# Forward layer: token attention, gated recurrence, mixture of experts

A Trainium2 kernel in raw Bass, and a series of changes to it. Each change is traced through the code, then its result is given.

The kernel runs a layer as a sequence of blocks: attention over token classes, preparation of the recurrent inputs, the recurrence, its output projections, the experts and a final sum. In `recurrent_inputs` the 16 row pairs pass in 8 turns of two slots `s`, and the vector, scalar and tensor engines each run their own `step(t)`, with new work for turn `t` and older work for turn `t - 1`. The vector engine normalises rows into `x1[s]`, the tensor engine transposes them through `ps_x[s]` and projects them into `ps_qk[s]`, `ps[s]` and `ps_vg[s]`, and the scalar engine makes `x1_t[s]`, `sq[s]`, `beta[s]` and `sig[s]`. GpSimd takes inverse roots, and the vector engine writes `tab` and `g_tab`. Semaphores per slot order all of this: each rises by one per turn, and a wait on `START + i + 1` asks for turn `i` while `START + i` asks for the turn before it.

## The inputs

The reference program's inputs, by name, type and shape:

~~~text
x: int32 [32, 128]
L0_tok_emb_W: float32 [256, 64]
L0_tok_emb_b: float32 [256]
L0_tok_Wq: float32 [256, 256]
L0_tok_bq: float32 [256]
L0_tok_Wk: float32 [256, 256]
L0_tok_bk: float32 [256]
L0_tok_Wv: float32 [256, 256]
L0_tok_bv: float32 [256]
L0_tok_Wo: float32 [256, 256]
L0_tok_bo: float32 [256]
L0_attn_Wq: float32 [256, 256]
L0_attn_Wk: float32 [256, 256]
L0_attn_Wv: float32 [256, 256]
L0_attn_Wbeta: float32 [256, 16]
L0_attn_Wg: float32 [256, 256]
L0_attn_Wout: float32 [256, 256]
L0_attn_ln_g: float32 [256]
L0_attn_ln_b: float32 [256]
L0_ffn_gate_w: float32 [32, 256]
L0_ffn_gate_b: float32 [32]
L0_ffn_w1: float32 [32, 257, 1024]
L0_ffn_w2: float32 [32, 1025, 256]
~~~

## The kernel

This version passes the check below. Parts that the changes do not touch are left out, as marked.

~~~python
import concourse.bass as bass
from concourse import mybir
from contextlib import ExitStack
F32 = mybir.dt.float32
I32 = mybir.dt.int32
ALU = mybir.AluOpType
ACT = mybir.ActivationFunctionType
AX = mybir.AxisListType
P = 128
B, T = 32, 128
E, C = 256, 64
H, D = 16, 16
X, HID, TOPK = 32, 1024, 8
KT = E // P
PAIRS = B // 2
HP = H // 2
GB = P // H
QB = P // X
QUADS = B // QB
NPROJ = 4 * E + H
HT = HID // P
EPS = 1e-5
BIG = 1e30
START = 16
class Chain:
    def __init__(self, eng, sem):
        self.eng, self.sem, self.base, self.k, self.i, self.per, self.first = eng, sem, 0, 0, None, 0, 0
    def value(self):
        if self.i is None:
            return self.base + self.k
        return self.i * self.per + (self.base + self.k - self.first * self.per)
    def link(self, ins):
        self.k += 1
        ins.then_inc(self.sem, 1)
        self.eng.wait_ge(self.sem, self.value())
    def enter(self, i, per, first=0):
        self.base, self.k, self.i, self.per, self.first = self.base + self.k, 0, i, per, first
    def leave(self, end):
        assert self.k == self.per, (self.k, self.per)
        self.base, self.k, self.i = self.base + (end - self.first) * self.per, 0, None
def tower(nc, a, out):
    with ExitStack() as life:
        sems = {}
        fresh = []
        def sem(name):
            assert name not in sems, name
            sems[name] = life.enter_context(nc.semaphore(name))
            if "chain" not in name:
                fresh.append(sems[name])
            return sems[name]
        def sb(ctx, name, shape, dt=F32, side=None):
            return ctx.enter_context(nc.sbuf_tensor(name, shape, dt, **({"side": side} if side else {})))
        def pb(ctx, name, width):
            return ctx.enter_context(nc.psum_tensor(name, [P, width], F32))
# ... lines 55 to 59 left out
        m["rec_out"] = nc.dram_tensor("rec_out", [B, E, T], F32, kind="Internal").ap()
        m["exp_out"] = nc.dram_tensor("exp_out", [B, X, E], F32, kind="Internal").ap()
        m["ident"] = sb(life, "ident", [P, P])
        m["mhalf"] = sb(life, "mhalf", [P, 2 * PAIRS])
        for name, shape in (("w_out", [P, KT, E]), ("lng", [P, E]), ("lnb", [P, E]), ("gw", [X, E]), ("gb", [P, 1])):
            m[name] = sb(life, name, shape)
        tables = life.enter_context(ExitStack())
        m["h_tab"] = sb(tables, "h_tab", [P, PAIRS, E], side="right")
        m["g_tab"] = sb(tables, "g_tab", [P, PAIRS, E], side="right")
        m["onehot"] = sb(tables, "onehot", [P, PAIRS, T], side="right")
        m["ao"] = sb(tables, "ao", [P, QB, KT, T], side="right")
        m["gq"] = sb(tables, "gq", [P, 2, E], side="right")
        m["sel"] = sb(tables, "sel", [P, 4, 32], side="right")
        for name, shape in (("cnt", [P, PAIRS]), ("stats6", [P, PAIRS, 6]), ("same_half", [P, P])):
            m[name] = sb(tables, name, shape, side="right")
        with ExitStack() as front:
            token_attention(nc, a, m, sem, lambda n, s, d=F32: sb(front, n, s, d))
        held = life.enter_context(ExitStack())
        m["tab"] = sb(held, "tab", [P, PAIRS, 4, E])
        with ExitStack() as front:
            recurrent_inputs(nc, a, m, sem, lambda n, s, d=F32: sb(front, n, s, d))
        with ExitStack() as mid:
            recurrence(nc, a, m, sem, lambda n, s, d=F32: sb(mid, n, s, d), lambda n, w: pb(mid, n, w))
        held.close()
        for name, shape in (("h2", [P, B, E]), ("picked", [P, QUADS, T]), ("merged", [P, KT, X, B]),
                            ("b1_sb", [X, HID]), ("b2_sb", [X, E])):
            m[name] = sb(life, name, shape)
        weights = life.enter_context(ExitStack())
        m["w1_sb"] = [sb(weights, "w1_sb0", [P, QB, KT, HID])]
# ... lines 89 to 98 left out
        combine(nc, m, sem, out)
def row_statistics(nc, ch, six, mean, var, tmp, eps):
    nc.vector.tensor_tensor(tmp, six[:, :, 1], six[:, :, 4], ALU.subtract)
    nc.vector.tensor_tensor(mean, six[:, :, 1], six[:, :, 4], ALU.add)
    ch.link(nc.vector.tensor_tensor(var, six[:, :, 2], six[:, :, 5], ALU.add))
    nc.vector.scalar_tensor_tensor(tmp, tmp, 0.25, tmp, ALU.mult, ALU.mult)
    nc.vector.tensor_scalar(mean, mean, 0.5, None, ALU.mult)
    ch.link(nc.vector.tensor_scalar(var, var, 1.0 / E, eps, ALU.mult, ALU.add))
    return nc.vector.tensor_tensor(var, var, tmp, ALU.add)
def bcast_rows(vec, parts=P):
    return vec.partition_broadcast(parts)
def token_attention(nc, a, m, sem, sb):
    ident, onehot, h_tab = m["ident"], m["onehot"], m["h_tab"]
    emb_w = sb("emb_w", [P, KT, C])
    emb_bc = sb("emb_bc", [P, KT])
    w_nat = sb("w_nat", [P, 4, KT, E])
    w_t = sb("w_t", [P, 4, KT, E])
    bqk = sb("bqk", [P, 2, KT])
    bv_b, bo_b = sb("bv_b", [P, E]), sb("bo_b", [P, E])
    tok = sb("tok", [P, PAIRS, T], I32)
    cid = sb("cid", [P, 1])
    col_head = sb("col_head", [P, GB])
    row_half = sb("row_half", [P, 2])
    ident64 = sb("ident64", [P, C])
    cnt, stats6, same_half = m["cnt"], m["stats6"], m["same_half"]
    cnt1, absent = sb("cnt1", [P, PAIRS]), sb("absent", [P, PAIRS])
    log_diag = sb("log_diag", [P, PAIRS, C])
    logc = sb("logc", [P, PAIRS, C])
    emb_t = sb("emb_t", [P, KT, P])
    q_t = sb("q_t", [P, KT, P])
    k_t = sb("k_t", [P, KT, C])
    k_heads = sb("k_heads", [P, KT, GB, C])
    v_tab = sb("v_tab", [P, E])
    v_pair = sb("v_pair", [P, HP, 2 * D + 2])
    base = sb("base", [P, E])
    score = sb("score", [P, H, C])
    with ExitStack() as ctx:
        ps = [ctx.enter_context(nc.psum_tensor(f"s_ps{i}", [P, 512], F32)) for i in range(8)]
# ... lines 137 to 144 left out
        def _(sp):
            m["start"](sp)
            for s in range(2):
                src = a["x"].rearrange("(r s) t -> s r t", s=2)[s]
                sp.dma_start(tok[s * C:(s + 1) * C], src.partition_broadcast(C)).then_inc(ld_x, 16)
            for n, w in enumerate(("L0_tok_Wq", "L0_tok_Wk", "L0_tok_Wv", "L0_tok_Wo")):
                sp.dma_start(w_nat[:, n], a[w].rearrange("(k p) i -> p k i", p=P)).then_inc(ld_w, 16)
        @block.scalar
        def _(act):
            act.dma_start(emb_w[:], a["L0_tok_emb_W"].rearrange("(k p) c -> p k c", p=P)).then_inc(ld_e, 16)
            act.dma_start(emb_bc[:], a["L0_tok_emb_b"].rearrange("(k p) -> p k", p=P), allow_slow_non_contiguous=True).then_inc(ld_e, 16)
            act.dma_start(bqk[:, 0], a["L0_tok_bq"].rearrange("(k p) -> p k", p=P), allow_slow_non_contiguous=True).then_inc(ld_e, 16)
            act.dma_start(bqk[:, 1], a["L0_tok_bk"].rearrange("(k p) -> p k", p=P), allow_slow_non_contiguous=True).then_inc(ld_e, 16)
            act.dma_start(bv_b[:], bcast_rows(a["L0_tok_bv"])).then_inc(ld_e, 16)
            act.dma_start(bo_b[:], bcast_rows(a["L0_tok_bo"])).then_inc(ld_e, 16)
            for n in range(4):
                act.wait_ge(w_tp, START + n + 1)
                nc.scalar.copy(w_t[:, n], ps[n][:].rearrange("p (k o) -> p k o", k=KT)).then_inc(w_cp, 1)
            act.wait_ge(c1_ok, START + 1)
            nc.scalar.activation(cnt1[:], cnt1[:], ACT.Ln).then_inc(ln_ok, 1)
            for k in range(KT):
                act.wait_ge(s_mm, START + k + 1)
                nc.scalar.copy(score[:, k * GB:(k + 1) * GB], ps[2 + k][:].rearrange("p (h c) -> p h c", c=C))
            for k in range(2):
                act.wait_ge(c_mm, START + k + 1)
                nc.scalar.copy(logc[:, k * PAIRS // 2:(k + 1) * PAIRS // 2], ps[6 + k][:].rearrange("p (r c) -> p r c", c=C))
        @block.gpsimd
        def _(pool):
            pch = Chain(pool, sem("p_chain0"))
            pch.link(nc.gpsimd.memset(ident[:], 0.0))
            pch.link(nc.gpsimd.affine_select(out=ident[:], in_=ident[:], compare_op=ALU.not_equal, fill=1.0,
                                             base=0, pattern=[[-1, P]], channel_multiplier=1))
            for s in range(2):
                pch.link(nc.gpsimd.iota(cid[s * C:(s + 1) * C], pattern=[[0, 1]], base=0, channel_multiplier=1,
                                        allow_small_or_imprecise_dtypes=True))
            pch.link(nc.gpsimd.memset(m["mhalf"][:], -0.5))
# ... lines 181 to 184 left out
            pch.link(nc.gpsimd.affine_select(out=col_head[:], in_=col_head[:], compare_op=ALU.is_ge, fill=0.0,
                                             base=0, pattern=[[-D, GB]], channel_multiplier=1))
            pch.link(nc.gpsimd.affine_select(out=col_head[:], in_=col_head[:], compare_op=ALU.is_ge, fill=0.0,
                                             base=D - 1, pattern=[[D, GB]], channel_multiplier=-1))
# ... lines 189 to 192 left out
            for s in range(2):
                pch.link(nc.gpsimd.memset(same_half[s * C:(s + 1) * C, s * C:(s + 1) * C], 1.0))
            nc.gpsimd.tensor_tensor(ident64[:], ident[:, 0:C], ident[:, C:P], ALU.add).then_inc(masks, 1)
        @block.vector
        def _(dve):
# ... lines 198 to 207 left out
            ch.link(nc.vector.reduce_sum(cnt[:], onehot[:], AX.X))
            nc.vector.tensor_scalar(cnt1[:], cnt[:], 1.0, None, ALU.max).then_inc(c1_ok, 1)
            nc.vector.tensor_scalar(absent[:], cnt[:], 1.0, 0.0, ALU.subtract, ALU.min)
            dve.wait_ge(q_mm, START + 1)
# ... lines 212 to 218 left out
            for k in range(KT):
                last = nc.vector.tensor_tensor(k_heads[:, k], k_t[:, k].unsqueeze(1).broadcast_to([P, GB, C]),
                                               col_head[:].unsqueeze(2).broadcast_to([P, GB, C]), ALU.mult)
            last.then_inc(k_ok, 1)
            dve.wait_ge(ln_ok, START + 1)
            ch.link(nc.vector.scalar_tensor_tensor(cnt1[:], absent[:], BIG, cnt1[:], ALU.mult, ALU.add))
            nc.vector.tensor_tensor(log_diag[:], ident64[:].unsqueeze(1).broadcast_to([P, PAIRS, C]),
                                    cnt1[:].unsqueeze(2).broadcast_to([P, PAIRS, C]), ALU.mult).then_inc(c_dg, 1)
            dve.wait_ge(e_tp, START + 1)
            ch.link(nc.vector.tensor_tensor(v_tab[:], ps[5][:, 0:E], bv_b[:], ALU.add))
            half = row_half[:].unsqueeze(1)
            nc.vector.tensor_tensor(v_pair[:, :, 0:2 * D].rearrange("p g (s d) -> p g s d", d=D),
                                    v_tab[:].rearrange("p (g s d) -> p g s d", s=2, d=D),
                                    half.unsqueeze(3).broadcast_to([P, HP, 2, D]), ALU.mult)
            ch.link(nc.vector.tensor_copy(v_pair[:, :, 2 * D:], half.broadcast_to([P, HP, 2])))
            ch.link(nc.vector.tensor_tensor(base[:], ps[5][:, E:2 * E], bo_b[:], ALU.add))
        @block.tensor
        def _(pe):
# ... lines 237 to 267 left out
            for k in range(2):
                nc.tensor.matmul(ps[6 + k][:], same_half[:],
                                 log_diag[:, k * PAIRS // 2:(k + 1) * PAIRS // 2].rearrange("p r c -> p (r c)"),
                                 start=True, stop=True).then_inc(c_mm, 1)
    with ExitStack() as ctx:
        def sbx(n, s):
            return ctx.enter_context(nc.sbuf_tensor(n, s, F32))
        logit = [sbx(f"logit{i}", [P, H, C]) for i in range(2)]
        prob = [sbx(f"prob{i}", [P, H * C]) for i in range(2)]
        prob_t = [sbx(f"prob_t{i}", [P, HP, P]) for i in range(2)]
        top = [sbx(f"top{i}", [P, H]) for i in range(2)]
        rden = [sbx(f"rden{i}", [P, HP, 2]) for i in range(2)]
        cx = [sbx(f"cx{i}", [P, E]) for i in range(2)]
        cx_t = [sbx(f"cx_t{i}", [P, KT, P]) for i in range(2)]
        bn = [sbx(f"bn{i}", [P, 6]) for i in range(2)]
        yrow = [sbx(f"yrow{i}", [P, E]) for i in range(2)]
        ps_t = [ctx.enter_context(nc.psum_tensor(f"ps_t{i}", [P, HP * P], F32)) for i in range(2)]
        ps_c = [ctx.enter_context(nc.psum_tensor(f"ps_c{i}", [P, 512], F32)) for i in range(2)]
        ps_y = [ctx.enter_context(nc.psum_tensor(f"ps_y{i}", [P, 512], F32)) for i in range(2)]
        block = ctx.enter_context(nc.Block())
        def par(name):
            return [sem(f"{name}{i}") for i in range(2)]
        lg_ok, ex_ok, pt_mm, pt_ok, cx_mm, cx_ok, ct_mm, ct_ok, y_mm, y_ok = (
            par(n) for n in ("lg_ok", "ex_ok", "pt_mm", "pt_ok", "cx_mm", "cx_ok", "ct_mm", "ct_ok", "y_mm", "y_ok"))
        sc_ok = par("sc_ok")
        TURNS = PAIRS // 2
        @block.sync
        def _(sp):
            m["start"](sp)
        @block.gpsimd
        def _(pool):
            with nc.gpsimd.Fori(0, TURNS) as i:
                for s in range(2):
                    pool.wait_ge(ex_ok[s], START + i)
                    nc.gpsimd.tensor_tensor(logit[s][:], score[:],
                                            logc[:, bass.ds(2 * i + s, 1)].broadcast_to([P, H, C]), ALU.add)\
                        .then_inc(sc_ok[s], 1)
        @block.vector
        def _(dve):
            ch = Chain(dve, sem("v_chain1"))
            def softmax_input(i, s):
                dve.wait_ge(sc_ok[s], START + i + 1)
                ch.link(nc.vector.reduce_max(top[s][:], logit[s][:], AX.X))
                nc.vector.tensor_tensor(logit[s][:], logit[s][:], top[s][:].unsqueeze(2).broadcast_to([P, H, C]),
                                        ALU.subtract).then_inc(lg_ok[s], 1)
            def finish(i, s):
                dve.wait_ge(cx_mm[s], START + i + 1)
                c = ps_c[s][:, 0:HP * (2 * D + 2)].rearrange("p (g n) -> p g n", g=HP)
                ch.link(nc.vector.reciprocal(rden[s][:], c[:, :, 2 * D:]))
                nc.vector.tensor_tensor(cx[s][:].rearrange("p (g s d) -> p g s d", s=2, d=D),
                                        c[:, :, 0:2 * D].rearrange("p g (s d) -> p g s d", d=D),
                                        rden[s][:].unsqueeze(3).broadcast_to([P, HP, 2, D]),
                                        ALU.mult).then_inc(cx_ok[s], 1)
            def output(i, s, r):
                dve.wait_ge(y_mm[s], START + i + 1)
                ch.link(nc.vector.tensor_tensor(yrow[s][:], ps_y[s][:, E:2 * E], base[:], ALU.add))
                ch.link(nc.vector.bn_stats(bn[s][:], yrow[s][:]))
                nc.vector.tensor_copy(stats6[:, bass.ds(r, 1)], bn[s][:].unsqueeze(1))
                nc.vector.tensor_copy(h_tab[:, bass.ds(r, 1)], yrow[s][:].unsqueeze(1)).then_inc(y_ok[s], 1)
            def step(t, new=True, older=True):
                if new:
                    softmax_input(t, 0)
                if older:
                    for s in range(2):
                        finish(t - 2, s)
                if new:
                    softmax_input(t, 1)
                if older:
                    for s in range(2):
                        output(t - 2, s, 2 * (t - 2) + s)
            step(0, older=False)
            step(1, older=False)
            with nc.vector.Fori(2, TURNS) as t:
                ch.enter(t, 2 * 4, 2)
                step(t)
            ch.leave(TURNS)
            step(TURNS, new=False)
            step(TURNS + 1, new=False)
        @block.scalar
        def _(act):
# ... lines 348 to 356 left out
            def copy_context(i, s):
                act.wait_ge(ct_mm[s], START + i + 1)
                act.wait_ge(y_mm[s], START + i)
                nc.scalar.copy(cx_t[s][:].rearrange("p k c -> p (k c)"), ps_y[s][:, 0:E]).then_inc(ct_ok[s], 1)
            def step(t, new=True, old=True, older=True):
                if old:
                    copy_prob(t - 1, 0)
                if new:
                    exponential(t, 0)
                if old:
                    copy_prob(t - 1, 1)
                if older:
                    for s in range(2):
                        copy_context(t - 2, s)
                if new:
                    exponential(t, 1)
# ... lines 373 to 379 left out
        def _(pe):
# ... lines 381 to 394 left out
            def transpose_context(i, s):
                pe.wait_ge(cx_ok[s], START + i + 1)
                pe.wait_ge(y_ok[s], START + i)
                for k in range(KT):
                    last = nc.tensor.transpose(ps_y[s][:, k * P:(k + 1) * P], cx[s][:, k * P:(k + 1) * P], ident[:])
                last.then_inc(ct_mm[s], 1)
            def project(i, s):
                pe.wait_ge(ct_ok[s], START + i + 1)
                for k in range(KT):
                    last = nc.tensor.matmul(ps_y[s][:, E:2 * E], cx_t[s][:, k], w_t[:, 3, k],
                                            start=k == 0, stop=k == KT - 1)
                last.then_inc(y_mm[s], 1)
            def step(t, new=True, old=True):
                for s in range(2):
                    if old:
                        context(t - 1, s)
                    if new:
                        transpose_prob(t, s)
                if old:
                    for s in range(2):
                        transpose_context(t - 1, s)
                    for s in range(2):
                        project(t - 1, s)
            step(0, old=False)
            with nc.tensor.Fori(1, TURNS) as t:
                step(t)
            step(TURNS, new=False)
UN = 8
UNITS = PAIRS * UN
TV = 2 * PAIRS
HB = E // KT // D
IB = 4
UT = 2 * IB * T
def recurrent_inputs(nc, a, m, sem, sb):
    ident, h_tab, g_tab, mhalf = m["ident"], m["h_tab"], m["g_tab"], m["mhalf"]
    cnt, stats6, same_half, tab = m["cnt"], m["stats6"], m["same_half"], m["tab"]
    w_all = sb("w_all", [P, KT, NPROJ])
    wn = sb("wn", [P, PAIRS])
    wm = sb("wm", [P, 2, PAIRS])
    dm = sb("dm", [P, PAIRS])
    ex2 = sb("ex2", [P, PAIRS])
    mean_row, var_row = sb("mean_row", [P, PAIRS]), sb("var_row", [P, PAIRS])
    mean_b = sb("mean_b", [P, PAIRS])
    varb = sb("varb", [P, 2, PAIRS])
    rstd = sb("rstd", [P, 2, PAIRS])
    shift_b = sb("shift_b", [P, PAIRS])
    with ExitStack() as ctx:
        def sbx(n, s):
            return ctx.enter_context(nc.sbuf_tensor(n, s, F32))
        x1 = [sbx(f"x1_{i}", [P, E]) for i in range(2)]
        x1_t = [sbx(f"x1_t{i}", [P, KT, P]) for i in range(2)]
        sq = [sbx(f"sq{i}", [P, 2 * H, D]) for i in range(2)]
        norm2 = [sbx(f"norm2_{i}", [P, 2 * H]) for i in range(2)]
        rnorm = [sbx(f"rnorm{i}", [P, 2 * H]) for i in range(2)]
        beta = [sbx(f"beta{i}", [P, H]) for i in range(2)]
        sig = [sbx(f"sig{i}", [P, E]) for i in range(2)]
        ps = [ctx.enter_context(nc.psum_tensor(f"st_ps{i}", [P, 512], F32)) for i in range(2)]
        ps_x = [ctx.enter_context(nc.psum_tensor(f"ps_x{i}", [P, 512], F32)) for i in range(2)]
        ps_qk = [ctx.enter_context(nc.psum_tensor(f"ps_qk{i}", [P, 2 * E], F32)) for i in range(2)]
        ps_vg = [ctx.enter_context(nc.psum_tensor(f"ps_vg{i}", [P, 2 * E], F32)) for i in range(2)]
# ... lines 455 to 457 left out
        ld_a, w_ok, sum_mm, var_ok, std_ok, sh_ok = (
            sem(n) for n in ("ld_a", "w_ok", "sum_mm", "var_ok", "std_ok", "sh_ok"))
        x_ok, xt_mm, xt_ok, qk_mm, vg_mm, sq_ok, bt_ok, sg_ok, nm_ok, rn_ok, vg_free, tb_ok = (
            par(n) for n in ("x_ok", "xt_mm", "xt_ok", "qk_mm", "vg_mm", "sq_ok", "bt_ok", "sg_ok", "nm_ok", "rn_ok",
                             "vg_free", "tb_ok"))
        TURNS = PAIRS // 2
        @block.sync
        def _(sp):
            m["start"](sp)
            for n, w in enumerate(("L0_attn_Wq", "L0_attn_Wk", "L0_attn_Wv", "L0_attn_Wg")):
                sp.dma_start(w_all[:, :, n * E:(n + 1) * E], a[w].rearrange("(k p) o -> p k o", p=P)).then_inc(ld_a, 16)
            sp.dma_start(w_all[:, :, 4 * E:], a["L0_attn_Wbeta"].rearrange("(k p) o -> p k o", p=P)).then_inc(ld_a, 16)
        @block.gpsimd
        def _(pool):
            pool.wait_ge(var_ok, START + 1)
            nc.gpsimd.tensor_tensor(rstd[:], varb[:], mhalf[:].rearrange("p (n r) -> p n r", n=2), ALU.pow)\
                .then_inc(std_ok, 1)
            def roots(i, s):
                pool.wait_ge(nm_ok[s], START + i + 1)
                pool.wait_ge(tb_ok[s], START + i)
                nc.gpsimd.tensor_tensor(rnorm[s][:], norm2[s][:], mhalf[:], ALU.pow).then_inc(rn_ok[s], 1)
            with nc.gpsimd.Fori(0, TURNS) as i:
                for s in range(2):
                    roots(i, s)
        @block.vector
        def _(dve):
            ch = Chain(dve, sem("v_chain3"))
            mean_r, var_r = mean_row[:], var_row[:]
            nc.vector.tensor_scalar(wn[:], cnt[:], 1.0 / T, None, ALU.mult)
            ch.link(row_statistics(nc, ch, stats6[:], mean_r, var_r, dm[:], 0.0))
            nc.vector.tensor_tensor(wm[:, 0], wn[:], mean_r, ALU.mult).then_inc(w_ok, 1)
            dve.wait_ge(sum_mm, START + 1)
            ch.link(nc.vector.tensor_tensor(dm[:], mean_r, ps[0][:, 0:PAIRS], ALU.subtract))
            ch.link(nc.vector.tensor_tensor(ex2[:], dm[:], dm[:], ALU.mult))
            ch.link(nc.vector.tensor_tensor(ex2[:], ex2[:], var_r, ALU.add))
            nc.vector.tensor_tensor(wm[:, 1], wn[:], ex2[:], ALU.mult).then_inc(w_ok, 1)
            nc.vector.tensor_copy(mean_b[:], ps[0][:, 0:PAIRS])
            dve.wait_ge(sum_mm, START + 2)
            ch.link(nc.vector.tensor_scalar(varb[:, 0], ps[1][:, 0:PAIRS], EPS, None, ALU.add))
            nc.vector.scalar_tensor_tensor(varb[:, 1], varb[:, 0], EPS, var_r, ALU.mult, ALU.add).then_inc(var_ok, 1)
            dve.wait_ge(std_ok, START + 1)
            nc.vector.scalar_tensor_tensor(shift_b[:], mean_b[:], -1.0, rstd[:, 0], ALU.mult, ALU.mult)\
                .then_inc(sh_ok, 1)
            def rows(i, s, r):
                dve.wait_ge(xt_mm[s], START + i)
                nc.vector.tensor_scalar(x1[s][:].unsqueeze(1), h_tab[:, bass.ds(r, 1)], mean_row[:, bass.ds(r, 1)],
                                        rstd[:, 1, bass.ds(r, 1)], ALU.subtract, ALU.mult).then_inc(x_ok[s], 1)
            def norms(i, s):
                dve.wait_ge(sq_ok[s], START + i + 1)
                dve.wait_ge(rn_ok[s], START + i)
                ch.link(nc.vector.reduce_sum(norm2[s][:], sq[s][:], AX.X))
                nc.vector.tensor_scalar(norm2[s][:], norm2[s][:], 1e-24, None, ALU.max).then_inc(nm_ok[s], 1)
            def values(i, s, r):
                dve.wait_ge(sg_ok[s], START + i + 1)
                nc.vector.tensor_tensor(tab[:, bass.ds(r, 1), 3].rearrange("p o (h d) -> p (o h) d", d=D),
                                        ps_vg[s][:, 0:E].rearrange("p (h d) -> p h d", d=D),
                                        beta[s][:].unsqueeze(2).broadcast_to([P, H, D]), ALU.mult)
                nc.vector.tensor_tensor(g_tab[:, bass.ds(r, 1)], ps_vg[s][:, E:].unsqueeze(1), sig[s][:].unsqueeze(1),
                                        ALU.mult).then_inc(vg_free[s], 1)
            def table(i, s, r):
                dve.wait_ge(rn_ok[s], START + i + 1)
                ch.link(nc.vector.tensor_tensor(
                    tab[:, bass.ds(r, 1), 0:2].rearrange("p o j (h d) -> p (o j h) d", d=D),
                    ps_qk[s][:].rearrange("p (h d) -> p h d", d=D),
                    rnorm[s][:].unsqueeze(2).broadcast_to([P, 2 * H, D]), ALU.mult))
                nc.vector.tensor_tensor(tab[:, bass.ds(r, 1), 2].rearrange("p o (h d) -> p (o h) d", d=D),
                                        tab[:, bass.ds(r, 1), 1].rearrange("p o (h d) -> p (o h) d", d=D),
                                        beta[s][:].unsqueeze(2).broadcast_to([P, H, D]), ALU.mult).then_inc(tb_ok[s], 1)
            def step(t, new=True, old=True):
                for s in range(2):
                    if new:
                        rows(t, s, 2 * t + s)
                    if old:
                        norms(t - 1, s)
                        values(t - 1, s, 2 * (t - 1) + s)
                        table(t - 1, s, 2 * (t - 1) + s)
# ... lines 534 to 540 left out
        def _(act):
            def copy_rows(i, s):
                act.wait_ge(xt_mm[s], START + i + 1)
                act.wait_ge(qk_mm[s], START + i)
                act.wait_ge(vg_mm[s], START + i)
                nc.scalar.copy(x1_t[s][:].rearrange("p k c -> p (k c)"), ps_x[s][:, 0:E]).then_inc(xt_ok[s], 1)
            def activations(i, s):
                act.wait_ge(qk_mm[s], START + i + 1)
                act.wait_ge(tb_ok[s], START + i)
                nc.scalar.square(sq[s][:], ps_qk[s][:].rearrange("p (h d) -> p h d", d=D)).then_inc(sq_ok[s], 1)
                act.wait_ge(vg_mm[s], START + i + 1)
                nc.scalar.activation(beta[s][:], ps[s][:, 0:H], ACT.Sigmoid).then_inc(bt_ok[s], 1)
                nc.scalar.activation(sig[s][:], ps_vg[s][:, E:], ACT.Sigmoid).then_inc(sg_ok[s], 1)
            def hidden_rows(i, s, r):
                h = h_tab[:, bass.ds(r, 1)].rearrange("p o e -> p (o e)")
                nc.scalar.activation(h, h, ACT.Identity, bias=shift_b[:, bass.ds(r, 1)], scale=rstd[:, 0, bass.ds(r, 1)])
            def step(t, new=True, old=True):
                for s in range(2):
                    if old:
                        activations(t - 1, s)
                    if new:
                        copy_rows(t, s)
                    if old:
                        hidden_rows(t - 1, s, 2 * (t - 1) + s)
            nc.scalar.preload_act_table(ACT.Sigmoid)
            act.wait_ge(sh_ok, START + 1)
            step(0, old=False)
            with nc.scalar.Fori(1, TURNS) as t:
                step(t)
            step(TURNS, new=False)
        @block.tensor
        def _(pe):
            for n in range(2):
                pe.wait_ge(w_ok, START + n + 1)
                nc.tensor.matmul(ps[n][:, 0:PAIRS], same_half[:], wm[:, n], start=True, stop=True).then_inc(sum_mm, 1)
            pe.wait_ge(ld_a, START + 16 * 5)
            def transpose_rows(i, s):
                pe.wait_ge(x_ok[s], START + i + 1)
                pe.wait_ge(xt_ok[s], START + i)
                for k in range(KT):
                    last = nc.tensor.transpose(ps_x[s][:, k * P:(k + 1) * P], x1[s][:, k * P:(k + 1) * P], ident[:])
                last.then_inc(xt_mm[s], 1)
            def project(i, s):
                pe.wait_ge(xt_ok[s], START + i + 1)
                pe.wait_ge(tb_ok[s], START + i)
                for k in range(KT):
                    last = nc.tensor.matmul(ps_qk[s][:], x1_t[s][:, k], w_all[:, k, 0:2 * E],
                                            start=k == 0, stop=k == KT - 1)
                last.then_inc(qk_mm[s], 1)
                pe.wait_ge(bt_ok[s], START + i)
                pe.wait_ge(vg_free[s], START + i)
                for dst, lo, n in ((ps[s][:, 0:H], 4 * E, H), (ps_vg[s][:], 2 * E, 2 * E)):
                    for k in range(KT):
                        last = nc.tensor.matmul(dst, x1_t[s][:, k], w_all[:, k, lo:lo + n],
                                                start=k == 0, stop=k == KT - 1)
                last.then_inc(vg_mm[s], 1)
            def step(t, new=True, old=True):
                for s in range(2):
                    if old:
                        project(t - 1, s)
                    if new:
                        transpose_rows(t, s)
            step(0, old=False)
            with nc.tensor.Fori(1, TURNS) as t:
                step(t)
            step(TURNS, new=False)
class Unit:
    def __init__(self, i, n):
        while n >= 2 * UN:
            i, n = i + 1, n - 2 * UN
        while n < 0:
            i, n = i - 1, n + 2 * UN
        self.i, self.n = i, n
        self.u = 2 * UN * i + n
# ... lines 615 to 618 left out
def recurrence(nc, a, m, sem, sb, pb):
    ident, onehot, tab, sel, rec_out = m["ident"], m["onehot"], m["tab"], m["sel"], m["rec_out"]
    xtab = [sb(f"xtab{i}", [P, D, P]) for i in range(2)]
    utab = [sb(f"utab{i}", [P, D, P]) for i in range(2)]
# ... lines 623 to 633 left out
    TURNS = PAIRS // 2
    with ExitStack() as ctx:
# ... lines 636 to 662 left out
        def _(pool):
# ... lines 664 to 672 left out
            def late_updates(i, n):
# ... lines 674 to 677 left out
                nc.gpsimd.tensor_tensor(out, feat, k_feat.rearrange("p (h j) -> p h j", j=D).unsqueeze(1)
                                        .broadcast_to([P, D // 2, HB, D]), ALU.mult).then_inc(t_pool, 1)
            def turn(i, last=False):
                for n in range(2 * UN):
# ... lines 682 to 689 left out
        def _(act):
            def statics(i, n):
# ... lines 692 to 695 left out
                nc.scalar.copy(hot[x.s][:].unsqueeze(1), onehot[:, bass.ds(x.pair, 1)])
                nc.scalar.copy(q_st[x.s][:].unsqueeze(1), tab[:, bass.ds(x.pair, 1), 0]).then_inc(st_ok, 1)
            def queries(i, n):
                x = Unit(i, n)
# ... lines 700 to 736 left out
        def _(dve):
            ch = Chain(dve, sem("v_chain4"))
            def tables(i, n, piece):
# ... lines 740 to 744 left out
                nc.vector.tensor_tensor(out, feat, ps_k[:, x.k * P:(x.k + 1) * P]
                                        .rearrange("p (h j) -> p h j", j=D).unsqueeze(1)
                                        .broadcast_to([P, D // 2, HB, D]), ALU.mult).then_inc(t_dve, 1)
            def scan(i, n):
                x = Unit(i, n)
# ... lines 750 to 845 left out
def load_output_constants(eng, a, m, done):
# ... lines 847 to 850 left out
    for j in range(QB):
        eng.dma_start(m["gb"][j * X:(j + 1) * X], a["L0_ffn_gate_b"].unsqueeze(1)).then_inc(done, 16)
def load_quad(eng, m, i):
    eng.dma_start(m["ao"][:].rearrange("p j k t -> p (j k) t"),
                  m["rec_out"][bass.ds(QB * i, QB)].rearrange("b (k p) t -> p (b k) t", p=P)).then_inc(m["o_ld"], 16)
def recurrent_outputs(nc, a, m, sem, sb, replace_tables):
# ... lines 857 to 882 left out
    with ExitStack() as ctx:
        ps_a = ctx.enter_context(nc.psum_tensor("pq_a", [P, QB, E], F32))
        ps_g = ctx.enter_context(nc.psum_tensor("pq_g", [P, QB, E], F32))
        ps_z = ctx.enter_context(nc.psum_tensor("pq_z", [P, QB, E], F32))
        ps_h = ctx.enter_context(nc.psum_tensor("pq_h", [P, QB, E], F32))
# ... lines 888 to 924 left out
        def scalar_program(act, tail):
# ... lines 926 to 953 left out
            def entries(i):
# ... lines 955 to 958 left out
                last.then_inc(o_hot, 1)
                nc.scalar.copy(hq[:], h_tab[:, bass.ds(2 * i, 2)]).then_inc(o_hot, 1)
            def step(t, new=True, old=True, older=True):
                if older:
                    copy_x2(t - 2)
                if old:
                    copy_z(t - 1)
                if new:
                    gate_entries(t)
                if older:
                    exponential(t - 2)
                if old:
                    copy_h2(t - 1)
                if older:
                    copy_picks(t - 2)
                if new:
                    entries(t)
                if older:
                    copy_merged(t - 2)
# ... lines 978 to 986 left out
        def gpsimd_program(pool, tail):
# ... lines 988 to 995 left out
            def keep_picks(i):
                pool.wait_ge(o_pm, START + i + 1)
                nc.gpsimd.tensor_copy(picked[:, bass.ds(i, 1)], pm[:].unsqueeze(1)).then_inc(o_pmc, 1)
            def step(t, new=True, old=True, older=True):
                if new:
                    root(0, t)
                    scale(t)
                if old:
                    root(1, t - 1)
                if older:
                    keep_picks(t - 2)
# ... lines 1007 to 1017 left out
        def vector_program(dve, tail):
            def statistics(src, n, i):
# ... lines 1020 to 1023 left out
                ch.link(last)
                row_statistics(nc, ch, bn[:], mean[:, n], ve[:, n], tmp[:], EPS).then_inc(o_bn[n], 1)
            def input_statistics(i):
                dve.wait_ge(o_at, START + i + 1)
                statistics(ps_a, 0, i)
# ... lines 1029 to 1035 left out
            def gate(i):
                dve.wait_ge(o_gt, START + i + 1)
                dve.wait_ge(o_zs, START + i + 1)
                nc.vector.tensor_tensor(z[:], z[:], ps_g[:], ALU.mult).then_inc(o_z, 1)
            def normalise_h2(i):
                statistics(ps_h, 1, i)
# ... lines 1042 to 1047 left out
            def softmax_input(i):
                dve.wait_ge(o_lg, START + i + 1)
                ch.link(nc.vector.tensor_scalar(lg[:], ps_g[:, 0, 0:T], gb[:, 0:1], None, ALU.add))
                nc.vector.tensor_reduce(nmx[:], lg[:], AX.X, ALU.max, negate=True).then_inc(o_nm, 1)
            def pick(i):
# ... lines 1053 to 1060 left out
                dve.wait_ge(o_pmc, START + i)
                nc.vector.scalar_tensor_tensor(pm[:], rep[:], 0.0, pr[:], ALU.is_lt, ALU.mult).then_inc(o_pm, 1)
            def step(t, new=True, old=True, older=True):
                if old:
                    gate(t - 1)
                if new:
                    input_statistics(t)
                if older:
                    softmax_input(t - 2)
                if new:
                    normalise(t)
                if older:
                    pick(t - 2)
                if old:
                    normalise_h2(t - 1)
# ... lines 1076 to 1148 left out
            def step(t, new=True, old=True, older=True):
                if older:
                    transpose_x2(t - 2)
                if new:
                    transpose_in(t)
                if old:
                    transpose_z(t - 1, t - 1 if older else 0)
                if older:
                    logits(t - 2)
                if old:
                    residual_and_project(t - 1)
                if older:
                    merge(t - 2)
                if new:
                    gates(t, t - 1 if older else 0)
# ... lines 1164 to 1177 left out
                def _(sp):
                    sync_program(sp, tail)
                @block.scalar
                def _(act):
                    scalar_program(act, tail)
                @block.gpsimd
                def _(pool):
                    gpsimd_program(pool, tail)
                @block.vector
                def _(dve):
                    vector_program(dve, tail)
                @block.tensor
                def _(pe):
                    tensor_program(pe, tail)
# ... lines 1192 to 1202 left out
def experts(nc, a, m, sem, sb):
# ... lines 1204 to 1210 left out
    with ExitStack() as ctx:
        ps_1 = [ctx.enter_context(nc.psum_tensor(f"ps_1{s}", [P, HID], F32)) for s in range(2)]
        ps_t = ctx.enter_context(nc.psum_tensor("ps_ht", [P, HT, P], F32))
        ps_2 = [ctx.enter_context(nc.psum_tensor(f"ps_2{s}", [P, 512], F32)) for s in range(2)]
# ... lines 1215 to 1218 left out
        TURNS = X // QB // 2
# ... lines 1220 to 1268 left out
        def _(dve):
            with nc.vector.Fori(0, TURNS) as i:
                for s in range(2):
                    dve.wait_ge(l2[1 - s], START + 2 * i + 2 * s)
                    for h in range(2):
                        dve.wait_ge(ht, START + 4 * i + 2 * s + h + 1)
                        half = slice(h * HT // 2, (h + 1) * HT // 2)
                        nc.vector.tensor_copy(h_t[:, half], ps_t[:, half]).then_inc(htok, 1)
                    dve.wait_ge(l2[s], START + 2 * i + 2)
                    nc.vector.tensor_copy(eo[:, bass.ds(2 * i + s, 1)], ps_2[s][:, 0:E].unsqueeze(1)).then_inc(eo_ok, 1)
        @block.tensor
        def _(pe):
# ... lines 1281 to 1330 left out
def combine(nc, m, sem, out):
    h2, picked, exp_out = m["h2"], m["picked"], m["exp_out"]
    with ExitStack() as ctx:
        def sbx(n, s):
            return ctx.enter_context(nc.sbuf_tensor(n, s, F32))
        oq = sbx("oq", [P, QUADS, E])
        res = [sbx(f"res{s}", [P, QB, E]) for s in range(2)]
        ps_o = [ctx.enter_context(nc.psum_tensor(f"ps_fo{j}", [P, 512], F32)) for j in range(QB)]
        ps_o2 = [ctx.enter_context(nc.psum_tensor(f"ps_go{j}", [P, 512], F32)) for j in range(QB)]
# ... lines 1340 to 1345 left out
        TURNS = QUADS // 2
        @block.sync
        def _(sp):
            m["start"](sp)
            src = exp_out.rearrange("(q j) x e -> (j x) q e", j=QB)
            for h in range(2):
                quads = slice(h * QUADS // 2, (h + 1) * QUADS // 2)
                sp.dma_start(oq[:, quads], src[:, quads]).then_inc(f_ld, 16)
                sp.wait_ge(f_ld, START + 16 * (h + 1))
        @block.tensor
        def _(pe):
            for q in range(QUADS):
                i, s = divmod(q, 2)
                if q % (QUADS // 2) == 0:
                    pe.wait_ge(f_ld, START + (32 if q else 16))
                pe.wait_ge(f_add[s], START + i)
                for j in range(QB):
                    rows = slice(j * X, (j + 1) * X)
                    last = nc.tensor.matmul(psx[s][j][:, 0:E], picked[rows, q], oq[rows, q], start=True, stop=True)
                last.then_inc(f_mm[s], 1)
        @block.vector
        def _(dve):
            with nc.vector.Fori(0, TURNS) as i:
                for s in range(2):
                    dve.wait_ge(f_mm[s], START + i + 1)
                    dve.wait_ge(f_out[s], START + 16 * i)
                    for j in range(QB):
                        last = nc.vector.tensor_tensor(res[s][:, bass.ds(j, 1)], psx[s][j][:, 0:E].unsqueeze(1),
                                                       h2[:, bass.ds(2 * QB * i + QB * s + j, 1)], ALU.add)
                    last.then_inc(f_add[s], 1)
        @block.scalar
        def _(act):
            dst = out.rearrange("(q j) t e -> q t j e", j=QB)
            with nc.scalar.Fori(0, TURNS) as i:
                for s in range(2):
                    act.wait_ge(f_add[s], START + i + 1)
                    act.dma_start(dst[bass.ds(2 * i + s, 1)].rearrange("q t j e -> (q t) j e"), res[s][:])\
                        .then_inc(f_out[s], 16)
            for s in range(2):
                act.wait_ge(f_out[s], START + 16 * TURNS)
_INS = ["x", "L0_tok_emb_W", "L0_tok_emb_b", "L0_tok_Wq", "L0_tok_bq", "L0_tok_Wk", "L0_tok_bk", "L0_tok_Wv",
# ... lines 1387 to 1389 left out
def kernel(**inputs):
# ... lines 1391 to 1396 left out
    for name in _INS:
        v = _np.ascontiguousarray(inputs[name])
        arrays[f"in_{name}"] = v
        args[name] = nc.dram_tensor(f"in_{name}", v.shape, _mybir.dt.from_np(v.dtype), kind="ExternalInput").ap()
    out = nc.dram_tensor("out_dram", (B, T, E), _mybir.dt.float32, kind="ExternalOutput").ap()
# ... lines 1402 to 1405 left out
~~~

## The check

Each version is built for the chip and then run in the instruction-level simulator with its race detector on. The run must end, and the outputs must be finite and agree with the reference within bounds. A version can fail by a data race (a PSUM bank conflict among them), a semaphore race, a deadlock, NaN or inf, wrong values, a read of memory that it has not written, or a refusal by the build. The simulator fills memory that was never written with NaN and refuses most reads of bytes that still belong to an earlier tile.

## Change 1, to the kernel above

~~~diff
--- before.py
+++ after.py
@@ -508,10 +508,11 @@
                 ch.link(nc.vector.reduce_sum(norm2[s][:], sq[s][:], AX.X))
                 nc.vector.tensor_scalar(norm2[s][:], norm2[s][:], 1e-24, None, ALU.max).then_inc(nm_ok[s], 1)
             def values(i, s, r):
-                dve.wait_ge(sg_ok[s], START + i + 1)
+                dve.wait_ge(bt_ok[s], START + i + 1)
                 nc.vector.tensor_tensor(tab[:, bass.ds(r, 1), 3].rearrange("p o (h d) -> p (o h) d", d=D),
                                         ps_vg[s][:, 0:E].rearrange("p (h d) -> p h d", d=D),
                                         beta[s][:].unsqueeze(2).broadcast_to([P, H, D]), ALU.mult)
+                dve.wait_ge(sg_ok[s], START + i + 1)
                 nc.vector.tensor_tensor(g_tab[:, bass.ds(r, 1)], ps_vg[s][:, E:].unsqueeze(1), sig[s][:].unsqueeze(1),
                                         ALU.mult).then_inc(vg_free[s], 1)
             def table(i, s, r):
@@ -562,7 +563,6 @@
                         copy_rows(t, s)
                     if old:
                         hidden_rows(t - 1, s, 2 * (t - 1) + s)
-            nc.scalar.preload_act_table(ACT.Sigmoid)
             act.wait_ge(sh_ok, START + 1)
             step(0, old=False)
             with nc.scalar.Fori(1, TURNS) as t:
~~~

The change makes `values` wait on `bt_ok[s]` before the product into `tab`, moves its `sg_ok[s]` wait ahead of the product into `g_tab`, and drops the Sigmoid table preload. Two things are to be checked: whether `bt_ok[s]` implies that `beta[s]` and `ps_vg[s]` are complete, and whether the vector and scalar engines never access the PSUM bank of `ps_vg[s]` at the same time.

`activations` waits for `vg_mm[s]` at `START + i + 1`, then runs the Sigmoid into `beta[s]`, which raises `bt_ok[s]`, and after it the Sigmoid into `sig[s]`, which raises `sg_ok[s]`. `project` raises `vg_mm[s]` on its last matmul, the second one into `ps_vg[s]`, and matmuls complete in program order. A met wait on `bt_ok[s]` therefore finds `beta[s]` and all of `ps_vg[s]` complete.

`ps_vg[s]` is `[P, 2 * E]` in fp32, which is 512 values or 2048 bytes per partition: one whole bank. The `sig[s]` Sigmoid reads columns 256 to 511 and the product into `tab` reads columns 0 to 255, both on 128 partitions. In turn 0 with `s` = 0, `bt_ok[0]` reaches `START + 1` when `beta[0]` is done. The scalar engine goes on to its read of `ps_vg[0]`, the vector engine starts its own, and the `sg_ok[s]` wait now stands behind that product.

The Trainium skill, on its page "PSUM — Partial Sum Buffer", counts two engines' reads of one bank and quadrant as a collision even on disjoint columns. Nothing orders these two reads of `ps_vg[0]`, so they race, and on a chip they can collide too.

Verdict: it fails with a data race.

Result: the version failed with a data race.

~~~text
PsumBankConflict: PSUM bank conflict (core 0): DVE READ(ps_vg0) and the earlier Activation READ(ps_vg0) both use PSUM bank 6, partitions 0-31, and nothing orders them: the earlier instruction is Activation instruction #68 and engine DVE is only synchronized with Activation instructions through #67. Two engines may not access one 2048-byte PSUM bank within the same 32-partition quadrant at the same time, reads included and whether or not their bytes overlap (here partitions 0-127 on Activation and 0-127 on DVE): the bank is one single-ported RAM per partition and the hardware does not arbitrate. On trn2 the NEFF runs to completion and NRT reports TRAINIUM_NC_ERROR_TYPE_PSUM_COLLISION (NRT_EXEC_COMPLETED_WITH_ERR, code 1004), a colliding read can return corrupted data and a colliding Activation or DVE write is mostly dropped; measured for every pairing of a PE write, an Activation read or write and a DVE read or write in one block, clean across quadrants and across banks. Order the two with a semaphore wait, or put them on different banks. (neuron-cc's scheduler fences such pairs, in a pass concourse does not run; Tile serializes the accesses to each PSUM bank.)
[cut]
~~~

## Change 2, to the kernel above

This one passes the check and is taken as given; a later change starts from it.

~~~diff
--- before.py
+++ after.py
@@ -556,13 +556,11 @@
                 nc.scalar.activation(h, h, ACT.Identity, bias=shift_b[:, bass.ds(r, 1)], scale=rstd[:, 0, bass.ds(r, 1)])
             def step(t, new=True, old=True):
                 for s in range(2):
-                    if old:
-                        activations(t - 1, s)
                     if new:
                         copy_rows(t, s)
                     if old:
+                        activations(t - 1, s)
                         hidden_rows(t - 1, s, 2 * (t - 1) + s)
-            nc.scalar.preload_act_table(ACT.Sigmoid)
             act.wait_ge(sh_ok, START + 1)
             step(0, old=False)
             with nc.scalar.Fori(1, TURNS) as t:
@@ -596,10 +594,10 @@
                 last.then_inc(vg_mm[s], 1)
             def step(t, new=True, old=True):
                 for s in range(2):
+                    if new:
+                        transpose_rows(t, s)
                     if old:
                         project(t - 1, s)
-                    if new:
-                        transpose_rows(t, s)
             step(0, old=False)
             with nc.tensor.Fori(1, TURNS) as t:
                 step(t)
~~~

## Change 3, to the kernel above

This one passes the check and is taken as given; a later change starts from it.

~~~diff
--- before.py
+++ after.py
@@ -512,6 +512,7 @@
                 nc.vector.tensor_tensor(tab[:, bass.ds(r, 1), 3].rearrange("p o (h d) -> p (o h) d", d=D),
                                         ps_vg[s][:, 0:E].rearrange("p (h d) -> p h d", d=D),
                                         beta[s][:].unsqueeze(2).broadcast_to([P, H, D]), ALU.mult)
+                dve.wait_ge(sg_ok[s], START + i + 1)
                 nc.vector.tensor_tensor(g_tab[:, bass.ds(r, 1)], ps_vg[s][:, E:].unsqueeze(1), sig[s][:].unsqueeze(1),
                                         ALU.mult).then_inc(vg_free[s], 1)
             def table(i, s, r):
@@ -562,7 +563,6 @@
                         copy_rows(t, s)
                     if old:
                         hidden_rows(t - 1, s, 2 * (t - 1) + s)
-            nc.scalar.preload_act_table(ACT.Sigmoid)
             act.wait_ge(sh_ok, START + 1)
             step(0, old=False)
             with nc.scalar.Fori(1, TURNS) as t:
~~~

## Change 4, on top of change 3

~~~diff
--- before.py
+++ after.py
@@ -512,7 +512,6 @@
                 nc.vector.tensor_tensor(tab[:, bass.ds(r, 1), 3].rearrange("p o (h d) -> p (o h) d", d=D),
                                         ps_vg[s][:, 0:E].rearrange("p (h d) -> p h d", d=D),
                                         beta[s][:].unsqueeze(2).broadcast_to([P, H, D]), ALU.mult)
-                dve.wait_ge(sg_ok[s], START + i + 1)
                 nc.vector.tensor_tensor(g_tab[:, bass.ds(r, 1)], ps_vg[s][:, E:].unsqueeze(1), sig[s][:].unsqueeze(1),
                                         ALU.mult).then_inc(vg_free[s], 1)
             def table(i, s, r):
~~~

The change removes the wait on `sg_ok[s]` that stands between the products into `tab` and `g_tab` in `values`. Two things are to be checked: whether the `sg_ok[s]` wait at the head of `values` orders the write of `sig[s]` before the `g_tab` product reads it, and whether `vg_free[s]` is raised only after every read of `ps_vg[s]` for that turn.

The scalar engine writes `sig[s]` in the last instruction of `activations(i, s)`, and that instruction itself carries `.then_inc(sg_ok[s], 1)`. There is one such increment per slot and turn. `values` still begins with `dve.wait_ge(sg_ok[s], START + i + 1)`, ahead of both products. The vector engine cannot reach the `g_tab` product without passing it, so `sig[s]` is written before it is read. The removed line asked for a count that this wait had already seen.

`ps_vg[s]` has three readers in a turn: the Sigmoid into `sig[s]`, the product into `tab`, and the product into `g_tab`. The Sigmoid is finished when the head wait passes, so no vector read shares the bank with it. The Trainium skill, on its page "PSUM — Partial Sum Buffer", describes the vector queue as strict FIFO. The `tab` product stands ahead of the `g_tab` product there, and `vg_free[s]` is attached to the latter, so it rises behind all three reads. `project` of the next turn waits for `vg_free[s]`, and earlier for `tb_ok[s]` from `table`, before it writes `ps_vg[s]` again.

Verdict: it passes the check.

Result: the version passed the check.

## Change 5, on top of change 2

~~~diff
--- before.py
+++ after.py
@@ -70,7 +70,7 @@
         m["ao"] = sb(tables, "ao", [P, QB, KT, T], side="right")
         m["gq"] = sb(tables, "gq", [P, 2, E], side="right")
         m["sel"] = sb(tables, "sel", [P, 4, 32], side="right")
-        for name, shape in (("cnt", [P, PAIRS]), ("stats6", [P, PAIRS, 6]), ("same_half", [P, P])):
+        for name, shape in (("cnt", [P, PAIRS]), ("mv", [P, PAIRS, 2]), ("same_half", [P, P])):
             m[name] = sb(tables, name, shape, side="right")
         with ExitStack() as front:
             token_attention(nc, a, m, sem, lambda n, s, d=F32: sb(front, n, s, d))
@@ -120,7 +120,7 @@
     col_head = sb("col_head", [P, GB])
     row_half = sb("row_half", [P, 2])
     ident64 = sb("ident64", [P, C])
-    cnt, stats6, same_half = m["cnt"], m["stats6"], m["same_half"]
+    cnt, mv, same_half = m["cnt"], m["mv"], m["same_half"]
     cnt1, absent = sb("cnt1", [P, PAIRS]), sb("absent", [P, PAIRS])
     log_diag = sb("log_diag", [P, PAIRS, C])
     logc = sb("logc", [P, PAIRS, C])
@@ -280,7 +280,6 @@
         cx = [sbx(f"cx{i}", [P, E]) for i in range(2)]
         cx_t = [sbx(f"cx_t{i}", [P, KT, P]) for i in range(2)]
         bn = [sbx(f"bn{i}", [P, 6]) for i in range(2)]
-        yrow = [sbx(f"yrow{i}", [P, E]) for i in range(2)]
         ps_t = [ctx.enter_context(nc.psum_tensor(f"ps_t{i}", [P, HP * P], F32)) for i in range(2)]
         ps_c = [ctx.enter_context(nc.psum_tensor(f"ps_c{i}", [P, 512], F32)) for i in range(2)]
         ps_y = [ctx.enter_context(nc.psum_tensor(f"ps_y{i}", [P, 512], F32)) for i in range(2)]
@@ -320,10 +319,10 @@
                                         ALU.mult).then_inc(cx_ok[s], 1)
             def output(i, s, r):
                 dve.wait_ge(y_mm[s], START + i + 1)
-                ch.link(nc.vector.tensor_tensor(yrow[s][:], ps_y[s][:, E:2 * E], base[:], ALU.add))
-                ch.link(nc.vector.bn_stats(bn[s][:], yrow[s][:]))
-                nc.vector.tensor_copy(stats6[:, bass.ds(r, 1)], bn[s][:].unsqueeze(1))
-                nc.vector.tensor_copy(h_tab[:, bass.ds(r, 1)], yrow[s][:].unsqueeze(1)).then_inc(y_ok[s], 1)
+                y = h_tab[:, bass.ds(r, 1)].rearrange("p o e -> p (o e)")
+                ch.link(nc.vector.tensor_tensor(y, ps_y[s][:, E:2 * E], base[:], ALU.add))
+                ch.link(nc.vector.bn_stats(bn[s][:], y))
+                nc.vector.bn_aggr(mv[:, bass.ds(r, 1)].rearrange("p o s -> p (o s)"), bn[s][:]).then_inc(y_ok[s], 1)
             def step(t, new=True, older=True):
                 if new:
                     softmax_input(t, 0)
@@ -427,13 +426,12 @@
 UT = 2 * IB * T
 def recurrent_inputs(nc, a, m, sem, sb):
     ident, h_tab, g_tab, mhalf = m["ident"], m["h_tab"], m["g_tab"], m["mhalf"]
-    cnt, stats6, same_half, tab = m["cnt"], m["stats6"], m["same_half"], m["tab"]
+    cnt, mv, same_half, tab = m["cnt"], m["mv"], m["same_half"], m["tab"]
     w_all = sb("w_all", [P, KT, NPROJ])
     wn = sb("wn", [P, PAIRS])
     wm = sb("wm", [P, 2, PAIRS])
     dm = sb("dm", [P, PAIRS])
     ex2 = sb("ex2", [P, PAIRS])
-    mean_row, var_row = sb("mean_row", [P, PAIRS]), sb("var_row", [P, PAIRS])
     mean_b = sb("mean_b", [P, PAIRS])
     varb = sb("varb", [P, 2, PAIRS])
     rstd = sb("rstd", [P, 2, PAIRS])
@@ -482,9 +480,8 @@
         @block.vector
         def _(dve):
             ch = Chain(dve, sem("v_chain3"))
-            mean_r, var_r = mean_row[:], var_row[:]
-            nc.vector.tensor_scalar(wn[:], cnt[:], 1.0 / T, None, ALU.mult)
-            ch.link(row_statistics(nc, ch, stats6[:], mean_r, var_r, dm[:], 0.0))
+            mean_r, var_r = mv[:, :, 0], mv[:, :, 1]
+            ch.link(nc.vector.tensor_scalar(wn[:], cnt[:], 1.0 / T, None, ALU.mult))
             nc.vector.tensor_tensor(wm[:, 0], wn[:], mean_r, ALU.mult).then_inc(w_ok, 1)
             dve.wait_ge(sum_mm, START + 1)
             ch.link(nc.vector.tensor_tensor(dm[:], mean_r, ps[0][:, 0:PAIRS], ALU.subtract))
@@ -500,7 +497,7 @@
                 .then_inc(sh_ok, 1)
             def rows(i, s, r):
                 dve.wait_ge(xt_mm[s], START + i)
-                nc.vector.tensor_scalar(x1[s][:].unsqueeze(1), h_tab[:, bass.ds(r, 1)], mean_row[:, bass.ds(r, 1)],
+                nc.vector.tensor_scalar(x1[s][:].unsqueeze(1), h_tab[:, bass.ds(r, 1)], mv[:, bass.ds(r, 1), 0],
                                         rstd[:, 1, bass.ds(r, 1)], ALU.subtract, ALU.mult).then_inc(x_ok[s], 1)
             def norms(i, s):
                 dve.wait_ge(sq_ok[s], START + i + 1)
@@ -508,10 +505,11 @@
                 ch.link(nc.vector.reduce_sum(norm2[s][:], sq[s][:], AX.X))
                 nc.vector.tensor_scalar(norm2[s][:], norm2[s][:], 1e-24, None, ALU.max).then_inc(nm_ok[s], 1)
             def values(i, s, r):
-                dve.wait_ge(sg_ok[s], START + i + 1)
+                dve.wait_ge(bt_ok[s], START + i + 1)
                 nc.vector.tensor_tensor(tab[:, bass.ds(r, 1), 3].rearrange("p o (h d) -> p (o h) d", d=D),
                                         ps_vg[s][:, 0:E].rearrange("p (h d) -> p h d", d=D),
                                         beta[s][:].unsqueeze(2).broadcast_to([P, H, D]), ALU.mult)
+                dve.wait_ge(sg_ok[s], START + i + 1)
                 nc.vector.tensor_tensor(g_tab[:, bass.ds(r, 1)], ps_vg[s][:, E:].unsqueeze(1), sig[s][:].unsqueeze(1),
                                         ALU.mult).then_inc(vg_free[s], 1)
             def table(i, s, r):
~~~

The change writes rows straight into `h_tab`, replaces `stats6` and `row_statistics` there with `bn_aggr` into `mv`, and splits the wait in `values` into `bt_ok[s]` and `sg_ok[s]`. Two things are to be checked: whether `mv` holds each row's finished mean and variance when `recurrent_inputs` reads it, and whether the vector and scalar engines never access `ps_vg[s]`'s PSUM bank at once.

`output(i, s, r)` links the sum into `h_tab` and then `bn_stats` through `ch.link`, so `bn[s]` is finished before `bn_aggr` reads it. With 8 turns and two slots, `r` covers all 16 columns of `mv`. In `recurrent_inputs` the vector engine first writes `wn` under a link and waits for it, and only then reads `mean_r` from `mv`. Every `bn_aggr` stands ahead of `wn` on the same FIFO queue, so `mv` holds.

`activations(0, 0)` runs the Sigmoid into `beta[0]`, which raises `bt_ok[0]` to `START + 1`, and then the Sigmoid into `sig[0]`, which reads `ps_vg[0][:, E:]`. `values` now starts its product into `tab` on that `bt_ok[0]` count and reads `ps_vg[0][:, 0:E]`. Both reads span 128 partitions of a tensor of 512 fp32 values per partition, 2048 bytes, hence one bank.

The `sg_ok[s]` wait, which would tell that the Sigmoid has ended, stands after the `tab` product. `sq_ok[0]` and `bt_ok[0]` both belong to earlier scalar instructions. Two engines may not read one bank in one quadrant at once, so these unordered reads of `ps_vg[0]` are a bank conflict, on a chip as well.

Verdict: it fails with a data race.

Result: the version failed with a data race.

~~~text
PsumBankConflict: PSUM bank conflict (core 0): DVE READ(ps_vg0) and the earlier Activation READ(ps_vg0) both use PSUM bank 6, partitions 0-31, and nothing orders them: the earlier instruction is Activation instruction #69 and engine DVE is only synchronized with Activation instructions through #68. Two engines may not access one 2048-byte PSUM bank within the same 32-partition quadrant at the same time, reads included and whether or not their bytes overlap (here partitions 0-127 on Activation and 0-127 on DVE): the bank is one single-ported RAM per partition and the hardware does not arbitrate. On trn2 the NEFF runs to completion and NRT reports TRAINIUM_NC_ERROR_TYPE_PSUM_COLLISION (NRT_EXEC_COMPLETED_WITH_ERR, code 1004), a colliding read can return corrupted data and a colliding Activation or DVE write is mostly dropped; measured for every pairing of a PE write, an Activation read or write and a DVE read or write in one block, clean across quadrants and across banks. Order the two with a semaphore wait, or put them on different banks. (neuron-cc's scheduler fences such pairs, in a pass concourse does not run; Tile serializes the accesses to each PSUM bank.)
[cut]
~~~
